# A change to a kernel

A Trainium2 kernel in raw Bass. Each change is traced through the code before it is run; then its result is given, and at the end why.

## The inputs

From the reference program:

~~~python
kernel_name = 'mk_cond_resid_d4_seqx_r8_71c83c'
~~~

The reference program's inputs, by name, type and shape:

~~~text
x: float32 [128, 32, 256]
itok_B_1_198: int32 [128]
itok_Bx257_0_4111: int32 [128, 257]
itok_B_37_3939: int32 [128]
itok_B_0_7: int32 [128]
itok_B_0_6: int32 [128]
L0_cond_weights: float32 [200, 32, 32]
L1_cond_Wq: float32 [256, 256]
L1_cond_Wk: float32 [128, 256]
L1_cond_Wv: float32 [128, 256]
L1_cond_Wo: float32 [256, 256]
L1_cond_q_norm_scale: float32 [32]
L1_cond_k_norm_scale: float32 [32]
L1_cond_k_blocks: float32 [4112, 4, 16, 32]
L1_cond_v_blocks: float32 [4112, 4, 16, 32]
L2_cond_weights: float32 [8, 32, 32]
L3_cond_W: float32 [256, 256]
L3_cond_A: float32 [8, 16, 256]
L3_cond_Bm: float32 [8, 256, 16]
L3_cond_scalings: float32 [8]
~~~

## The kernel

This version passes the check below. Parts that the changes do not touch are left out, as marked.

~~~python
import math
from contextlib import ExitStack
import concourse.bass as bass
from concourse import mybir
def cond_resid_kernel(
    nc, x, cond, table, kvlen, subj, adapt, w0, wq, wk, wv, wo, qscale, kscale, k_blocks, v_blocks, w2, w3, a3, b3, s3, out
):
    f32, bf16, i32 = mybir.dt.float32, mybir.dt.bfloat16, mybir.dt.int32
    ALU = mybir.AluOpType
    ACT = mybir.ActivationFunctionType
    AX = mybir.AxisListType
    B, C, T = x.shape
    NBLK = table.shape[1]
    POOL_BLOCKS, G, BLOCK, HD = k_blocks.shape
    H = wq.shape[0] // HD
    HPG = H // G
    KVD = G * HD
    WINDOW = 128
    W = 11
    WP = 12
    KEYS = W * BLOCK
    GB = 8
    ROWS = GB * W
    NG = B // GB
    TB = 128 // C
    NT = B // TB
    NS = (C + BLOCK - 2) // BLOCK + 1
    NW = NS * B
    HB = BLOCK // 2
    HK = HB * W
# ... lines 31 to 37 left out
    x_t = x.rearrange("(n b) c t -> n (b c) t", b=TB)
    out_t = out.rearrange("(n b) c t -> n (b c) t", b=TB)
    k_old = k_blocks.rearrange("n g o d -> n (g o d)")
    v_old = v_blocks.rearrange("n g o d -> n (g o d)")
# ... lines 42 to 47 stand in the diff
    new_rows = new_d.rearrange("(s b o) c -> s b (o c)", b=B, o=BLOCK)
    ctx = ExitStack()
    with ctx:
        def sb(name, shape, dt=f32):
            return ctx.enter_context(nc.sbuf_tensor(name, shape, dt))
        def sem(name):
            return ctx.enter_context(nc.semaphore(name))
# ... lines 55 to 58 left out
        qs = [room[:, vg_at + GB * 2 * KVD + T * i:vg_at + GB * 2 * KVD + T * i + T] for i in range(2)]
# ... lines 60 to 66 left out
        wnat = room[:, 0:20 * 128].rearrange("p (i d) -> p i d", i=20)
# ... lines 68 to 71 left out
        wpick = [room[:, pick_at:pick_at + C * C], proom[:, 0:C * C]]
        kv = room[:, vg_at:vg_at + 8 * 2 * KVD].rearrange("p (u c) -> p u c", u=8)
        x1s = [vroom[:, T * u:T * u + T] for u in range(4)]
# ... lines 75 to 82 left out
        q1s = [eroom[:, T * i:T * i + T] for i in range(6)]
# ... lines 84 to 86 left out
        ident = sb("ident", [128, 128])
        ones = sb("ones", [128, 128])
        iota_i = sb("iota_i", [128, NW], i32)
        iota = sb("iota", [128, NW])
        key_i = sb("key_i", [128, KEYS], i32)
        keypos = sb("keypos", [128, KEYS], bf16)
        part_i = sb("part_i", [128, 1], i32)
        part = sb("part", [128, 6])
# ... lines 95 to 98 left out
        of_group = sb("of_group", [128, NG])
# ... lines 100 to 104 left out
        subj_i = sb("subj_i", [128, 1], i32)
# ... lines 106 to 134 left out
        g_idx = sb("g_idx", [128, 4], i32)
        spread = sb("spread", [128, 3, 128])
        gspread = sb("gspread", [128, 2, GB, W])
# ... lines 138 to 144 stand in the diff
        gain = sb("gain", [128, 2, HD])
        ngain = sb("ngain", [128, 2, HD])
# ... lines 147 to 149 left out
        wqT = sb("wqT", [128, 2, T])
        woT = sb("woT", [128, HPG, T])
        w3T = sb("w3T", [128, 2, T])
        abT = sb("abT", [128, 2, T])
        bd = sb("bd", [128, NT, 128])
        old = [sb(f"old{i}", [128, 2, G * BLOCK * HD]) for i in range(2)]
        new = [sb(f"new{i}", [128, BLOCK, 2, KVD]) for i in range(2)]
        xin = [sb(f"xin{i}", [128, T]) for i in range(4)]
        kn = sb("key_norm", [128, 2, 8, H])
        rp = sb("rp", [128, 5, T])
# ... lines 160 to 173 stand in the diff
            if n < 4:
# ... lines 175 to 187 stand in the diff
        ps = [ps_u[i // 2][:, i % 2, :] for i in range(4)] + [
            ctx.enter_context(nc.psum_tensor(f"bank{i}", [128, 512], f32)) for i in range(4, 8)]
        ps_t, ps_o, ps_m = ps[4], ps[5], [ps[6], ps[7]]
        NORM_AT = TB * HPG * C
        s_len, s_tab, s_cond, s_subj, s_adapt = (sem(n) for n in ("len_in", "table_in", "cond_in", "subj_in", "adapt_in"))
# ... lines 193 to 199 stand in the diff
        s_vst = [sem(f"values_out{i}") for i in range(2)]
        s_vin = [sem(f"values_in{i}") for i in range(2)]
        s_spill = [sem(f"x1_out{i}") for i in range(4)]
        s_x1 = [sem(f"x1_in{i}") for i in range(4)]
        s_bg = [sem(f"base_in{i}") for i in range(4)]
# ... lines 205 to 211 stand in the diff
        s_cchain = sem("constant_made")
        s_dset = sem("setup_op")
        s_wrow, s_later, s_places, s_relay, s_reads = (sem(n) for n in ("wrow_ps", "later_ps", "positions_ps", "relay_ps", "reads_ps"))
        s_wt, s_wtc, s_trig, s_perm, s_w3i = (sem(n) for n in ("weights_turned", "weights_copied", "trig_ready", "base_permuted", "w3_plus_i"))
        s_crow, s_woh = sem("crow_ps"), sem("wo_by_head")
        s_zero, s_zfill = sem("zeros_made"), sem("second_blocks_zeroed")
        s_order = [sem(f"old_reordered{i}") for i in range(2)]
        s_gix = [sem("old_index_staged"), sem("new_index_staged")]
        s_sq, s_kms, s_sqrt, s_krope, s_qp = (
            sem(n) for n in ("keys_squared", "key_ms_ready", "key_root_ready", "key_rope_op", "q_projected"))
        s_look, s_passed, s_sp_passed = sem("slot_looked_up"), sem("pool_passed"), sem("sync_passed")
        s_l0, s_xtc, s_tr1, s_kvp, s_kvc, s_qc, s_x1c = (
            sem(n) for n in ("l0_done", "x1T_copied", "x1_turned", "kvq_projected", "kv_copied", "q_copied", "x1_copied"))
# ... lines 225 to 228 left out
        s_oc, s_pen1, s_pen, s_qrd = (sem(n) for n in ("oT_copied", "pen_distance", "pen_ready", "q_roped"))
# ... lines 230 to 232 left out
        mark = {}
# ... lines 234 to 257 left out
        for k in range(-8, LAST + 1):
            for step in fin_step(k) + prep_steps(k):
                bank = int(step[0][1]) % 2 if step in FIRST_KEYS else BANK[step[0]]
# ... lines 261 to 267 stand in the diff
            return tile - 2
# ... lines 269 to 285 left out
        def reordered_piece(i, which, piece):
            at = slice(4 * piece, 4 * piece + 4)
            return (new[i][0:ROWS, at, which, :].rearrange("p o (g d) -> p g o d", g=G),
                    old[i][0:ROWS, which, :].rearrange("p (g o d) -> p g o d", g=G, o=BLOCK)[:, :, at, :])
# ... lines 290 to 313 left out
        def _(dve):
            v = nc.vector
            done = [0]
            def put(ins):
                done[0] += 1
                ins.then_inc(s_dset, 1)
# ... lines 320 to 486 left out
            def rotate(src, cos_t, sin_t, index, i, parts=(0, 1)):
# ... lines 488 to 503 left out
                if 1 in parts:
# ... lines 505 to 507 left out
                    v.tensor_tensor(rp[:, 3 + i, :], rp[:, 1, :], rp[:, 2, :], ALU.add).then_inc(s_rope, 1)
            def scale_by_rstd(dst, dst_sem, index, i):
                outer, inner = dst.shape[1:3]
                dve.wait_ge(s_rope, ROPE * index + ROPE)
                dve.wait_ge(s_rstd, index + 1)
                per_head = rms[:, i, 2, :].rearrange("p (a h) -> p a h", a=outer).unsqueeze(3).broadcast_to([128, outer, inner, HD])
# ... lines 514 to 520 stand in the diff
                v.scalar_tensor_tensor(pick[:, :], iota[:, 0:NBLK], slots[:, NS + w:NS + w + 1], tab[:, :], ALU.is_equal, ALU.mult,
                                       accum_out=blk[:, NS + w:NS + w + 1]).then_inc(s_look, 1)
            def look_up_owner(w):
# ... lines 524 to 529 stand in the diff
            def source_of(i):
                return keys_of(i) if i < NT // 2 else q1s[i - NT // 2].rearrange("p (g h d) -> p g h d", g=G, d=HD)
            def rope_tables(i):
                which, tiles = (1, slice(2 * i, 2 * i + 2)) if i < NT // 2 else (0, slice(i - NT // 2, i - NT // 2 + 1))
                return ctab[:, which, tiles, :], stab[:, which, tiles, :]
            kops = [0]
            def kop(ins):
                kops[0] += 1
                ins.then_inc(s_krope, 1)
# ... lines 539 to 545 stand in the diff
                    def shaped(ap):
# ... lines 547 to 558 left out
                if cur is not None:
                    kwait(reduced)
                    v.tensor_scalar(kn[:, j, 1, :], kn[:, j, 0, :], 1.0 / HD, EPS, ALU.mult, ALU.add).then_inc(s_kms, 1)
                    kop(v.tensor_tensor(shaped(rp[:, 1, :]), src, over_heads(cos_t, 0, HD), ALU.mult))
                if prev is not None:
                    kwait(inverse)
# ... lines 565 to 572 stand in the diff
                if cur is not None:
                    rotated = kop(v.tensor_tensor(shaped(rp[:, 2, :])[:, :, :, HALF:HD], src[:, :, :, 0:HALF], over_heads(sin_t, HALF, HD), ALU.mult))
# ... lines 575 to 582 stand in the diff
                        dve.wait_ge(s_kr, cur - 1)
                    added = kop(v.tensor_tensor(rp[:, 3 + j, :], rp[:, 1, :], rp[:, 2, :], ALU.add))
                if prev is not None:
                    y = kn[:, i, 6, :]
                    kwait(better)
                    if prev < NT // 2:
                        dst, dst_sem = keys_of(prev), s_kr
                    else:
                        n = prev - NT // 2
                        kwait(kop(v.tensor_scalar(kn[:, i, 7, :], y, -0.5, None, ALU.mult)))
                        dst, dst_sem, y = qr[n][:, :].rearrange("p (h g d) -> p g h d", g=G, d=HD), s_qrd, kn[:, i, 7, :]
# ... lines 594 to 601 stand in the diff
                       ctab[:, 0, bass.ds(at, 1), :], stab[:, 0, bass.ds(at, 1), :], rope_of_tile(at), n % 2, parts)
            def scale_queries(it, n):
                scale_by_rstd(qr[n % 2][:, :].rearrange("p (h g d) -> p g h d", g=G, d=HD), s_qrd, rope_of_tile(4 * it + n), n % 2)
            def look_up_reads():
                dve.wait_ge(s_look, 2 * W)
                put(v.tensor_scalar(rtmp[:, 0, :], hits[:, 0:W], 0.0, SKIP, ALU.is_gt, ALU.mult))
                put(v.tensor_scalar(rtmp[:, 1, :], hits[:, 0:W], 0.0, SKIP, ALU.is_equal, ALU.mult))
                settled()
                put(v.tensor_tensor(rd[:, 0, :], rtmp[:, 0, :], blk[:, NS:NS + W], ALU.add))
                put(v.scalar_tensor_tensor(rd[:, 1, :], hits[:, 0:W], -1.0, rtmp[:, 1, :], ALU.add, ALU.add))
                settled()
                for j in range(2):
                    for f in range(GB):
                        put(v.tensor_scalar(gspread[:, j, f, :], rd[:, j, :], in_group[:, f:f + 1], None, ALU.mult))
                dve.wait_ge(s_adapt, 16)
                put(v.tensor_copy(cf[:, 2:3], adapt_i[:, :]))
                settled()
                put(v.tensor_scalar(adiag[:, :], ident[:, :], cf[:, 2:3], None, ALU.mult))
# ... lines 620 to 658 stand in the diff
                v.tensor_scalar(pens[:, tiles, :], pens[:, tiles, :], (WINDOW / 2.0) ** 2, None, ALU.is_gt).then_inc(s_pen, 1)
# ... lines 660 to 725 left out
        def _(pool):
# ... lines 727 to 740 left out
            def pick_weights(i, s_idx, idx, w):
                pool.wait_ge(s_idx, 16)
                pool.indirect_dma_start(out=wpick[i][:, :], out_offset=None, in_=w.rearrange("s c d -> s (c d)"),
                                        in_offset=bass.IndirectOffsetOnAxis(ap=idx[:, 0:1], axis=0),
                                        bounds_check=w.shape[0] - 1, oob_is_err=False).then_inc(s_pick[i], 16)
# ... lines 746 to 761 left out
            sel_v = mask_sel[:, :, :].rearrange("p s (f h t) -> p (s f) h t", h=HPG, t=C)
            make(pool.affine_select(out=sel_v, in_=sel_v, compare_op=ALU.not_equal, fill=NEG, base=0,
# ... lines 764 to 779 stand in the diff
                pool.wait_ge(s_ms, index + 1)
                pool.tensor_tensor(out=rms[:, i, 2, :], in0=rms[:, i, 1, :], in1=halfpow[:, :], op=ALU.pow).then_inc(s_rstd, 1)
            def scatter_pair(p):
                pool.wait_ge(s_kr, p + 1)
                past_waits()
                for n in (2 * p, 2 * p + 1):
                    landed = s_scat[n] if n < 8 else s_scat_mid if n < 24 else s_scat_end
# ... lines 787 to 806 left out
            def gather_new(i, g2, reordered):
                stage_index(i, 1, g2)
                pool.wait_ge(s_gix[1], g2 - 1)
                pool.wait_ge(s_order[i], reordered)
                past_waits()
                fetch_new(i, g_idx[0:ROWS, 2 * i + 1:2 * i + 2])
            pool.wait_ge(s_dset, mark["tokens"])
            pool.wait_ge(s_zfill, 16)
            for i in range(2):
# ... lines 816 to 826 stand in the diff
            for u in range(8):
                pool.wait_ge(s_scat[u], 16)
            pool.wait_ge(s_scat_end, 16 * 8)
            for i in range(2):
# ... lines 831 to 836 stand in the diff
                b = 16 * it + k
# ... lines 838 to 849 left out
        def _(sp):
            column = "(b u) -> b u"
            sp.dma_start(kvlen_i[:, :], kvlen.rearrange(column, u=1)).then_inc(s_len, 16)
            sp.dma_start(cond_i[:, :], cond.rearrange(column, u=1)).then_inc(s_cond, 16)
            sp.dma_start(table_i[:, :], table).then_inc(s_tab, 16)
            sp.dma_start(subj_i[:, :], subj.rearrange(column, u=1)).then_inc(s_subj, 16)
            for u in range(4):
# ... lines 857 to 876 stand in the diff
                sp.wait_ge(s_gnew[i], 16 * fills + 16)
                past_waits()
                sp.dma_start(v_d[g2, :, :].rearrange("(r o) c -> r o c", o=BLOCK), new[i][0:ROWS, :, 1, :]).then_inc(s_vst[i], 16)
            def load_values(i, fills, g2, freed):
                sp.wait_ge(s_vst[i], 16 * fills + 16)
                if freed is not None:
                    past_waits()
                    sp.wait_ge(s_pv, freed)
                past_waits()
                by_key = v_d[g2, :, :].rearrange("(f w o c) d -> o w f (c d)", f=GB, w=W, c=2)
# ... lines 887 to 905 stand in the diff
                    if n + 2 < NT:
                        sp.wait_ge(s_rope, ROPE * rope_of_tile(4 * it + n) + ROPE)
                        past_waits()
                        sp.dma_start(qs[n % 2][:, :], q_d[4 * it + n + 2, :, :]).then_inc(s_q[n % 2], 16)
# ... lines 910 to 926 left out
        def _(act):
# ... lines 928 to 931 left out
            a.activation(qr[1][:, :], zcol[:, :].broadcast_to([128, T]), ACT.Copy).then_inc(s_zero, 1)
            a.activation(bd[:, :, :].rearrange("p n d -> p (n d)"), zcol[:, :].broadcast_to([128, NT * 128]), ACT.Copy).then_inc(s_bdz, 1)
            act.dma_start(wnat[:, 0:2, :], wk.rearrange(halves, c=2)).then_inc(s_wk, 16)
            act.dma_start(wnat[:, 2:4, :], wv.rearrange(halves, c=2)).then_inc(s_wk, 16)
            act.dma_start(adapt_i[:, :], adapt.rearrange("(b u) -> b u", u=1)).then_inc(s_adapt, 16)
# ... lines 937 to 968 stand in the diff
                if n >= 4:
                    act.wait_ge(s_spill[n % 4], 16 * (n // 4))
                a.activation(x1s[n % 4][:, :], ps[2 + n % 2][:, 0:T], ACT.Copy).then_inc(s_x1c, 1)
            def squares(i, src):
# ... lines 973 to 975 left out
                a.activation(squares_of(i).rearrange("p (a h d) -> p a h d", a=outer, d=HD), src, ACT.Square).then_inc(s_sq, 1)
            def square_keys(p):
                tiles = old_by_tile[:, 2 * p - 8:2 * p - 6, :] if 4 <= p < 12 else kv[:, 2 * p % 8:2 * p % 8 + 2, :]
                act.wait_ge(s_kvc, 2 * p + 2)
                squares(p, tiles[:, :, 0:KVD].rearrange("p a (h d) -> p a h d", d=HD))
# ... lines 981 to 987 stand in the diff
                for r in range(2):
# ... lines 989 to 1041 stand in the diff
                if n == 2:
                    root(NT // 2)
# ... lines 1044 to 1057 stand in the diff
                    if half == 0 and k >= 4:
                        act.wait_ge(s_rec, 8 * it + k // 2 - 1)
                        act.wait_ge(s_pt, 16 * it + k - 2)
                    act.wait_ge(s_max, 16 * it + k + half + 1)
                    for i in range(2):
                        g = 2 * half + i
                        last = a.activation(pex[:, k // 2 % 2, g, :], ps_u[half][:, i, 0:KEYS], ACT.Exp,
# ... lines 1065 to 1109 left out
        def _(pe):
            mm, turn_over = nc.tensor.matmul, nc.tensor.transpose
            def turn_weights(i, bank):
                o = bank[:, :].rearrange("p (c o) -> p c o", c=2)
                for c in range(2):
                    for r in range(2):
                        dst = o[:, c, 128 * r:128 * r + 128]
                        if i == 0:
                            src = wnat[:, 2 * r + c, :]
                        elif i == 2:
                            src = wnat[:, 2 * r + c, :]
                        elif i == 4:
                            src = wnat[:, 16 + 2 * c + r, :]
                        else:
                            src = wnat[:, 4 * i + 2 * r + c, :]
                        last = turn_over(dst, src, ident[:, :])
                last.then_inc(s_wt, 1)
            def row_in_every_partition(s_done):
                mm(ps[6][:, 0:NW], ones[:, :], diag[:, :, :].rearrange("p s b -> p (s b)"), start=True, stop=True).then_inc(s_done, 1)
            def relay(rows, bank):
                for at, i in enumerate(rows):
                    last = mm(bank[:, NT * at:NT * at + NT], spread[:, i, :], of_tile[:, :], start=True, stop=True)
                return last
            pe.wait_ge(s_cchain, cmark_ones)
            pe.wait_ge(s_dset, mark["diag"])
            row_in_every_partition(s_wrow)
            pe.wait_ge(s_dset, mark["positions"])
# ... lines 1137 to 1164 stand in the diff
                pe.wait_ge(s_xtc, n + 1)
                if n >= 2:
# ... lines 1167 to 1169 left out
                for c in range(2):
                    last = turn_over(ps[2 + n % 2][:, 128 * c:128 * c + 128], xT[:, c, :], ident[:, :])
# ... lines 1172 to 1176 left out
            for n in range(NT):
# ... lines 1178 to 1180 left out
                if n == 0:
                    pe.wait_ge(s_dset, mark["owner"])
                    row_in_every_partition(s_crow)
                if n == 7:
# ... lines 1185 to 1205 stand in the diff
                if i >= 4:
                    pe.wait_ge(s_qc, i - 3)
                xT = x1T_tile(n)
# ... lines 1209 to 1221 stand in the diff
            pe.wait_ge(s_pen, 2)
# ... lines 1223 to 1340 left out
~~~

## The check

Each version is built for the chip and then run in the instruction-level simulator with its race detector on. The run must end, and the outputs must be finite and agree with the reference within bounds. A version can fail by a data race, a semaphore race, a deadlock, NaN or inf, wrong values, a read of memory that it has not written, or a refusal by the build. The simulator fills memory that was never written with NaN and refuses most reads of bytes that still belong to an earlier tile. The race detector takes semaphore waits and drains, with what follows from them, as order. Queue order serves between TensorE's matmuls and transposes, except in the row-tile case below; on another engine it does not order a compute instruction's write after an earlier compute instruction's read, whatever the distance. It also counts as data races, when nothing orders them, two engines on one PSUM bank and 32-partition quadrant, reads included; two matmuls from different row tiles of one tiling mode into one bank and quadrant; and two Pool instructions in which different Q7 cores both read or both write the same 16 partitions, the cores being counted from each operand's start partition. A wait on an engine's compute instruction covers its earlier compute instructions. Most reads of SBUF or PSUM bytes last written under another tensor's name are refused, padding included.

## Change 1, to the kernel above

~~~diff
--- before.py
+++ after.py
@@ -42,6 +42,7 @@
     q_d = nc.dram_tensor("q_spill", [NT, 128, T], f32, kind="Internal").ap()
     v_d = nc.dram_tensor("values_by_group", [NG, ROWS * BLOCK, KVD], f32, kind="Internal").ap()
     x1_d = nc.dram_tensor("x1_spill", [NT, 128, T], f32, kind="Internal").ap()
+    w0_d = nc.dram_tensor("w0_picked", [B, C * C], f32, kind="Internal").ap()
     w2_d = nc.dram_tensor("w2_picked", [B, C * C], f32, kind="Internal").ap()
     new_d = nc.dram_tensor("written_blocks", [NW * BLOCK, 2 * KVD], f32, kind="Internal").ap()
     new_blocks = new_d.rearrange("(n o) c -> n (o c)", o=BLOCK)
@@ -138,7 +139,7 @@
         tok_idx = sb("tok_idx", [128, NT], i32)
         tok_pos = sb("tok_pos", [128, NT])
         tok_off = sb("tok_off", [128, NT])
-        rd_idx = sb("rd_idx", [128, 2, NG], i32)
+        rd_idx = sb("rd_idx", [128, 2, NG + 1], i32)
         adiag = sb("adiag", [128, 128])
         amask = sb("amask", [128, B])
         scal_col = sb("scal_col", [128, 1])
@@ -160,14 +161,23 @@
         rms = sb("rms", [128, 2, 3, H])
         qr = [sb(f"qr{i}", [128, T]) for i in range(2)]
         qT = [sb(f"qT{i}", [128, GB, HPG, C]) for i in range(2)]
-        pens = sb("pens", [128, NT, KEYS], bf16)
+        pens_room = sb("pens_room", [128, NT * KEYS // 2])
+        pens = pens_room[:, :].bitcast(bf16).rearrange("p (n k) -> p n k", k=KEYS)
         nmax = sb("nmax", [128, 2, G])
         rsum = sb("rsum", [128, 2, G])
         rrec = sb("rrec", [128, 2, G])
         rrep = sb("rrep", [128, 2, G * HD])
         norm = [sb(f"norm{i}", [128, TB * HPG * C]) for i in range(2)]
         old_by_tile = old[1][:, :, :].rearrange("p j (u c) -> p (j u) c", c=2 * KVD)
-        new_by_tile = [new[i][:, :, :, :].rearrange("p o k c -> p o (k c)") for i in range(2)]
+        new_by_tile = new[1][:, :, :, :].rearrange("p o k c -> p o (k c)")
+        X_AHEAD = 6
+        x_ahead = [qT[i][:, :, :, :].rearrange("p f h t -> p (f h t)")[:, T * j:T * j + T] for i in range(2) for j in range(2)] + [
+            norm[i][:, :] for i in range(2)]
+        def x_tile(n):
+            if 4 <= n < 4 + X_AHEAD:
+                return x_ahead[n - 4]
+            return xin[n if n < 4 else (n - X_AHEAD) % 4][:, :]
+        IN_PENS = NT * KEYS // 2 // T
         def kv_tile(n):
             return old_by_tile[:, n - 8, :] if 8 <= n < 24 else kv[:, n % 8, :]
         def x1T_tile(n):
@@ -175,13 +185,17 @@
                 home = troom[:, T * n:T * n + T]
             elif n < 8:
                 home = vroom[:, T * n:T * n + T]
+            elif n < 8 + IN_PENS:
+                home = pens_room[:, T * (n - 8):T * (n - 8) + T]
             else:
-                home = new_by_tile[(n - 8) // 16][:, (n - 8) % 16, :]
+                home = new_by_tile[:, n - 8 - IN_PENS, :]
             return home.rearrange("p (c t) -> p c t", c=2)
-        QUERIES = list(range(8, 24)) + list(range(4)) + list(range(24, NT)) + list(range(4, 8))
-        spilled = [n for n in QUERIES if n >= 2]
+        QUERIES = list(range(8, NT)) + list(range(8))
+        spilled = [n for n in QUERIES if n >= 4]
+        spill_room = q1s[2:6] + [xin[u][:, :] for u in range(4)] + x1s
+        SPILLS = 12
         def q1_tile(n):
-            return q1s[n] if n < 2 else q1s[2 + spilled.index(n) % 4]
+            return q1s[n] if n < 2 else qs[n - 2] if n < 4 else spill_room[spilled.index(n) % SPILLS]
         def squares_of(i):
             return rp[:, 0, :] if i % 2 == 0 else qr[0][:, :]
         ps_u = [ctx.enter_context(nc.psum_tensor(f"score_banks{i}", [128, 2, 512], f32)) for i in range(2)]
@@ -193,7 +207,9 @@
         s_gain, s_scal = sem("gain_in"), sem("scal_in")
         s_wk, s_wq, s_wo, s_w3, s_ab = (sem(n) for n in ("wkv_in", "wq_in", "wo_in", "w3_in", "ab_in"))
         s_pick = [sem("w0_picked_in"), sem("w2_picked_in")]
-        s_pickw, s_w0t, s_bdc = sem("w2_picked_out"), sem("w0_turned"), sem("w0_copied")
+        s_pickw = [sem("w0_picked_out"), sem("w2_picked_out")]
+        s_bd0 = [sem(f"bd0_part{i}_in") for i in range(4)]
+        s_xahead, s_permd = sem("x_ahead_in"), sem("last_base_permuted")
         s_bd2, s_bdz = sem("bd2_in"), sem("bd_zeroed")
         s_xin = [sem(f"x_in{i}") for i in range(4)]
         s_q = [sem(f"q_in{i}") for i in range(2)]
@@ -205,7 +221,7 @@
         s_bs = [sem(f"base_out{i}") for i in range(2)]
         s_scat = [sem(f"tokens_out{i}") for i in range(8)]
         s_scat_mid, s_scat_end = sem("tokens_out_8_to_23"), sem("tokens_out_24_to_31")
-        s_qsp = [sem(f"q_out{i}") for i in range(4)]
+        s_qsp = [sem(f"q_out{i}") for i in range(SPILLS)]
         s_gold = [sem(f"old_in{i}") for i in range(2)]
         s_gnew = [sem(f"new_in{i}") for i in range(2)]
         s_out = [sem(f"out_done{i}") for i in range(2)]
@@ -261,7 +277,7 @@
                 place[step] = (bank, served[bank])
                 served[bank] += 1
         PER_LOOP = [16, 12]
-        LOOPS = B // 16 - 3
+        LOOPS = B // 16 - 2
         EARLY = 4
         ROPE = 6
         def rope_of_tile(tile):
@@ -514,7 +530,8 @@
                 v.tensor_tensor(dst, rp[:, 3 + i, :].rearrange("p (a h d) -> p a h d", a=outer, d=HD), per_head, ALU.mult).then_inc(dst_sem, 1)
             def first_pieces(i):
                 dve.wait_ge(s_gold[i], 32)
-                dve.wait_ge(s_qp, 1 + QUERIES.index((23, NT - 1)[i]))
+                if i == 1:
+                    dve.wait_ge(s_qp, 1 + QUERIES.index(NT - 1))
                 for piece in range(4):
                     v.tensor_copy(*reordered_piece(i, 0, piece)).then_inc(s_order[i], 1)
             def look_up_block(w):
@@ -524,6 +541,10 @@
                 dve.wait_ge(s_look, 2 * w + 1)
                 v.scalar_tensor_tensor(hjunk[:, :], wrow[:, :], blk[:, NS + w:NS + w + 1], crow[:, :], ALU.is_equal, ALU.mult,
                                        accum_out=hits[:, w:w + 1]).then_inc(s_look, 1)
+            def permute_last_base(j):
+                dve.wait_ge(s_bg[2 + j], 16)
+                v.tensor_copy(new[1][:, :, j, :].rearrange("p o (g d) -> p g o d", g=G),
+                              old[1][:, j, :].rearrange("p (g o d) -> p g o d", g=G, o=BLOCK)).then_inc(s_permd, 1)
             def keys_of(p):
                 tiles = old_by_tile[:, 2 * p - 8:2 * p - 6, :] if 4 <= p < 12 else kv[:, 2 * p % 8:2 * p % 8 + 2, :]
                 return tiles[:, :, 0:KVD].rearrange("p a (h d) -> p a h d", d=HD)
@@ -539,7 +560,7 @@
                 return kops[0]
             def kwait(upto):
                 dve.wait_ge(s_krope, upto)
-            def rope_step(cur, prev, lookup=None):
+            def rope_step(cur, prev, lookups=()):
                 if cur is not None:
                     j, src = cur % 2, source_of(cur)
                     outer, inner = src.shape[1:3]
@@ -565,8 +586,6 @@
                     once = kop(v.tensor_tensor(kn[:, i, 4, :], kn[:, i, 1, :], kn[:, i, 3, :], ALU.mult))
                 if cur is not None:
                     kop(v.tensor_tensor(shaped(rp[:, 2, :])[:, :, :, 0:HALF], src[:, :, :, HALF:HD], over_heads(sin_t, 0, HALF), ALU.mult))
-                elif lookup is not None:
-                    look_up_block(lookup)
                 if prev is not None:
                     kwait(once)
                     twice = kop(v.tensor_tensor(kn[:, i, 5, :], kn[:, i, 4, :], kn[:, i, 3, :], ALU.mult))
@@ -575,8 +594,6 @@
                 if prev is not None:
                     kwait(twice)
                     better = kop(v.scalar_tensor_tensor(kn[:, i, 6, :], kn[:, i, 5, :], -3.0, kn[:, i, 3, :], ALU.add, ALU.mult))
-                if cur is not None and lookup is not None:
-                    look_up_block(lookup)
                 if cur is not None:
                     kwait(rotated)
                     if cur >= 2:
@@ -594,8 +611,9 @@
                     a, h = dst.shape[1:3]
                     v.tensor_tensor(dst, rp[:, 3 + i, :].rearrange("p (a h d) -> p a h d", a=a, d=HD),
                                     y.rearrange("p (a h) -> p a h", a=a).unsqueeze(3).broadcast_to([128, a, h, HD]), ALU.mult).then_inc(dst_sem, 1)
-                if lookup is not None:
-                    look_up_owner(lookup)
+                for w in lookups:
+                    look_up_block(w)
+                    look_up_owner(w)
             def rotate_queries(it, n, parts):
                 at = 4 * it + n
                 rotate(qs[n % 2][:, :].rearrange("p (g h d) -> p g h d", g=G, d=HD),
@@ -620,39 +638,44 @@
                 mark["reads"] = done[0]
             def reads_out():
                 dve.wait_ge(s_reads, 1)
-                put(v.tensor_copy(rd_idx[0:ROWS, :, :].rearrange("p j n -> p (j n)"), ps[7][0:ROWS, 0:2 * NG]))
+                put(v.tensor_copy(rd_idx[0:ROWS, :, 0:NG], ps[7][0:ROWS, 0:2 * NG].rearrange("p (j n) -> p j n", j=2)))
+                put(v.tensor_copy(rd_idx[0:ROWS, 0, NG:NG + 1], ps[7][0:ROWS, NG - 1:NG]))
                 mark["second"] = done[0]
                 dve.wait_ge(s_scal, 16)
                 put(v.tensor_scalar(amask[:, :], ps[7][:, 128:128 + B], part[:, 5:6], scal_col[:, :], ALU.is_equal, ALU.mult))
                 mark["amask"] = done[0]
+            LOOKUPS = {2: (0,), 3: (1,), 4: (2,), 5: (3,), 6: (4, 5), 7: (6, 7), 8: (8, 9), 9: (10,)}
             for p in range(NT // 2):
-                rope_step(p, p - 1 if p > 0 else None, lookup=p - 4 if 4 <= p < 4 + W else None)
+                rope_step(p, p - 1 if p > 0 else None, lookups=LOOKUPS.get(p, ()))
                 if p == 0:
                     destinations()
                 if p == 1:
                     shifted_destinations()
-                if p == 4:
+                    for j in range(2):
+                        permute_last_base(j)
+                if p == 3:
                     dve.wait_ge(s_relay, 1)
                     put(v.tensor_copy(tok_idx[:, :], ps[6][:, 0:NT]))
                     mark["tokens"] = done[0]
-                if p == 2:
+                if p == 9:
+                    look_up_reads()
+                if p == 11:
+                    put(v.tensor_copy(keypos[:, :], key_i[:, :]))
+                    reads_out()
+                if p == 12:
                     dve.wait_ge(s_pick[1], 16)
                     put(v.tensor_scalar(wpick[1][:, ::C + 1], wpick[1][:, ::C + 1], 1.0, None, ALU.add))
                     mark["w1"] = done[0]
-                if p == W + 3:
-                    look_up_reads()
-            put(v.tensor_copy(keypos[:, :], key_i[:, :]))
-            reads_out()
             rope_step(None, NT // 2 - 1)
+            first_pieces(0)
             tables(0)
             settled()
-            first_pieces(0)
+            first_pieces(1)
             dve.wait_ge(s_zfill, 16)
             rope_step(NT // 2, None)
             rope_step(NT // 2 + 1, NT // 2)
             rope_step(None, NT // 2 + 1)
             kwait(kops[0])
-            first_pieces(1)
             for half in range(2):
                 tiles = slice(NT // 2 * half, NT // 2 * half + NT // 2)
                 dve.wait_ge(s_pen1, NT // 2 * half + NT // 2)
@@ -764,16 +787,12 @@
                                     pattern=[[-C, TB], [0, HPG], [-1, C]], channel_multiplier=1))
             assert made[0] == cmark_all
             pool.wait_ge(s_dset, mark["base"])
+            pool.wait_ge(s_pickw[0], 16)
             for i in range(2):
                 for j, src in enumerate((k_old, v_old)):
                     pool.indirect_dma_start(out=old[i][:, j, :], out_offset=None, in_=src,
                                             in_offset=bass.IndirectOffsetOnAxis(ap=base_idx[:, i:i + 1], axis=0),
                                             bounds_check=POOL_BLOCKS - 1, oob_is_err=False).then_inc(s_bg[2 * i + j], 16)
-            pick_weights(1, s_subj, subj_i, w2)
-            pool.wait_ge(s_w3, 32)
-            for r in range(2):
-                at = wnat[:, 12 + 3 * r, :]
-                pool.tensor_tensor(out=at, in0=at, in1=ident[:, :], op=ALU.add).then_inc(s_w3i, 1)
             def past_waits():
                 pool.sem_inc(s_passed, 1)
             def rstd(index, i):
@@ -816,11 +835,13 @@
                 pool.wait_ge(s_bs[i], 16)
             for p in range(NT // 2):
                 scatter_pair(p)
-                if p == 14:
+                if p == 0:
+                    pick_weights(1, s_subj, subj_i, w2)
+                if p == 8:
                     pool.wait_ge(s_dset, mark["second"])
                     past_waits()
                     fetch_old(0, rd_idx[0:ROWS, 0, 0:1])
-                if p == 15:
+                if p == 14:
                     pool.wait_ge(s_scat_mid, 16 * 16)
                     past_waits()
                     fetch_old(1, rd_idx[0:ROWS, 0, 1:2])
@@ -831,6 +852,11 @@
                 pool.wait_ge(s_order[i], 8)
                 past_waits()
                 fetch_new(i, rd_idx[0:ROWS, 1, i:i + 1])
+                if i == 0:
+                    pool.wait_ge(s_w3, 32)
+                    for r in range(2):
+                        at = wnat[:, 12 + 3 * r, :]
+                        pool.tensor_tensor(out=at, in0=at, in1=ident[:, :], op=ALU.add).then_inc(s_w3i, 1)
             for i in range(2):
                 fetch_old(i, rd_idx[0:ROWS, 0, i + 2:i + 3])
             def slot(it, k):
@@ -857,20 +883,35 @@
                 sp.dma_start(xin[u][:, :], x_t[u, :, :]).then_inc(s_xin[u], 16)
             def past_waits():
                 sp.sem_inc(s_sp_passed, 1)
+            def load_bd(w_d, part, landed):
+                tiles = slice(part * NT // 4, part * NT // 4 + NT // 4)
+                by_tile = w_d.rearrange("(n f) (c d) -> f c n d", f=TB, d=C)
+                for f in range(TB):
+                    sp.dma_start(bd[C * f:C * f + C, tiles, C * f:C * f + C], by_tile[f, :, tiles, :]).then_inc(landed, 16)
+            sp.wait_ge(s_dset, mark["w0"])
+            sp.dma_start(w0_d, wpick[0][:, :]).then_inc(s_pickw[0], 16)
+            sp.wait_ge(s_bdz, 1)
+            sp.wait_ge(s_pickw[0], 16)
+            for part in range(4):
+                load_bd(w0_d, part, s_bd0[part])
             for n in range(NT):
-                u = n % 4
-                if n + 4 < NT:
+                later = n + 4 + X_AHEAD if n < 4 else n + 4
+                if 4 + X_AHEAD <= later < NT:
                     sp.wait_ge(s_l0, n + 1)
-                    sp.dma_start(xin[u][:, :], x_t[n + 4, :, :]).then_inc(s_xin[u], 16)
+                    sp.dma_start(x_tile(later), x_t[later, :, :]).then_inc(s_xin[(later - X_AHEAD) % 4], 16)
                 sp.wait_ge(s_x1c, n + 1)
-                sp.dma_start(x1_d[n, :, :], x1s[u][:, :]).then_inc(s_spill[u], 16)
-                if n == 5:
+                sp.dma_start(x1_d[n, :, :], x1s[n % 4][:, :]).then_inc(s_spill[n % 4], 16)
+                if 12 <= n < 16:
+                    at, w, s_w = ((8, wo, s_wo), (12, w3, s_w3))[n // 2 % 2]
+                    rows = w[128 * (n % 2):128 * (n % 2) + 128, :]
+                    sp.dma_start(wnat[:, at + 2 * (n % 2):at + 2 * (n % 2) + 2, :], rows.rearrange("o (c d) -> o c d", c=2)).then_inc(s_w, 16)
+                if n == 16:
+                    sp.dma_start(wnat[:, 16:18, :], a3.rearrange("a r (c d) -> (a r) c d", c=2)).then_inc(s_ab, 16)
                     for c in range(2):
                         sp.dma_start(wnat[:, 18 + c, :].rearrange("p (a r) -> p a r", a=NA),
                                      b3[:, 128 * c:128 * c + 128, :].rearrange("a o r -> o a r")).then_inc(s_ab, 16)
-                if n == 12:
-                    sp.wait_ge(s_dset, mark["w1"])
-                    sp.dma_start(w2_d, wpick[1][:, :]).then_inc(s_pickw, 16)
+            sp.wait_ge(s_dset, mark["w1"])
+            sp.dma_start(w2_d, wpick[1][:, :]).then_inc(s_pickw[1], 16)
             for u in range(2):
                 sp.sem_inc(s_out[u], 16)
             def store_values(i, fills, g2):
@@ -887,19 +928,24 @@
                 for o in range(HB):
                     sp.dma_start(vg[i][W * o:W * o + W, :, :, :].rearrange("p f c d -> p f (c d)"), by_key[o]).then_inc(s_vin[i], 16)
             for i, n in enumerate(QUERIES):
-                if i == NT - 4:
-                    store_values(0, 0, 0)
-                if n >= 2:
-                    sp.wait_ge(s_qc, i + 1)
-                    sp.dma_start(q_d[n, :, :], q1_tile(n)).then_inc(s_qsp[spilled.index(n) % 4], 16)
-            load_values(0, 0, 0, None)
+                sp.wait_ge(s_qc, i + 1)
+                if n >= 4:
+                    slot_of = spilled.index(n) % SPILLS
+                    sp.dma_start(q_d[n, :, :], q1_tile(n)).then_inc(s_qsp[slot_of], 16)
+                elif n >= 2:
+                    sp.sem_inc(s_q[n - 2], 16)
+            store_values(0, 0, 0)
+            for u in range(SPILLS):
+                sp.wait_ge(s_qsp[u], 16 * len(spilled[u::SPILLS]))
             for u in range(4):
-                sp.wait_ge(s_qsp[u], 16 * len(spilled[u::4]))
                 sp.wait_ge(s_spill[u], 16 * (NT // 4))
-            for i in range(2):
-                sp.dma_start(qs[i][:, :], q_d[i + 2, :, :]).then_inc(s_q[i], 16)
             for u in range(4):
                 sp.dma_start(xin[u][:, :], x1_d[u, :, :]).then_inc(s_x1[u], 16)
+            load_values(0, 0, 0, None)
+            sp.wait_ge(s_pickw[1], 16)
+            by_tile = w2_d.rearrange("(n f) (c d) -> f c n d", f=TB, d=C)
+            for f in range(TB):
+                sp.dma_start(bd[C * f:C * f + C, :, C * f:C * f + C], by_tile[f]).then_inc(s_bd2, 16)
             def slot(it, k):
                 grp = k // 8 + 1
                 for n in rotated_tiles(k - 2):
@@ -937,32 +983,30 @@
             act.dma_start(gain[:, 0, :], qscale.partition_broadcast(128)).then_inc(s_gain, 16)
             act.dma_start(gain[:, 1, :], kscale.partition_broadcast(128)).then_inc(s_gain, 16)
             act.dma_start(scal_col[:, :], s3.rearrange("(a u) -> a u", u=1).broadcast_to([NA, RANK])).then_inc(s_scal, 16)
-            for at, w, s_w in ((4, wq, s_wq), (8, wo, s_wo), (12, w3, s_w3)):
-                for r in range(2):
-                    rows = w[128 * r:128 * r + 128, :]
-                    act.dma_start(wnat[:, at + 2 * r:at + 2 * r + 2, :], rows.rearrange(halves, c=2)).then_inc(s_w, 16)
-            act.dma_start(wnat[:, 16:18, :], a3.rearrange("a r (c d) -> (a r) c d", c=2)).then_inc(s_ab, 16)
-            act.wait_ge(s_zero, 1)
-            act.dma_start(new_rows[1].rearrange("b (o c) -> b o c", c=T), qr[1][:, :].unsqueeze(1).broadcast_to([128, BLOCK, T])).then_inc(s_zfill, 16)
+            for n in range(4, 4 + X_AHEAD):
+                act.dma_start(x_tile(n), x_t[n, :, :]).then_inc(s_xahead, 16)
+            for r in range(2):
+                rows = wq[128 * r:128 * r + 128, :]
+                act.dma_start(wnat[:, 4 + 2 * r:6 + 2 * r, :], rows.rearrange(halves, c=2)).then_inc(s_wq, 16)
             def copy_weights(i, dst, src):
                 act.wait_ge(s_wt, i + 1)
                 a.activation(dst[:, :, :].rearrange("p c o -> p (c o)"), src[:, :], ACT.Copy).then_inc(s_wtc, 1)
-            def permute_base(i, j):
-                act.wait_ge(s_bg[2 * i + j], 16)
-                a.activation(new[i][:, :, j, :].rearrange("p o (g d) -> p g o d", g=G),
-                             old[i][:, j, :].rearrange("p (g o d) -> p g o d", g=G, o=BLOCK), ACT.Copy).then_inc(s_perm, 1)
-                if j == 1:
-                    act.wait_ge(s_perm, 2 * i + 2)
-                    act.dma_start(new_rows[(0, NS - 1)[i]], new[i][:, :, :, :].rearrange("p o k c -> p (o k c)")).then_inc(s_bs[i], 16)
+            def permute_first_base(j):
+                act.wait_ge(s_bg[j], 16)
+                a.activation(new[0][:, :, j, :].rearrange("p o (g d) -> p g o d", g=G),
+                             old[0][:, j, :].rearrange("p (g o d) -> p g o d", g=G, o=BLOCK), ACT.Copy).then_inc(s_perm, 1)
+            def store_base(i, permuted):
+                act.wait_ge(permuted, 2)
+                act.dma_start(new_rows[(0, NS - 1)[i]], new[i][:, :, :, :].rearrange("p o k c -> p (o k c)")).then_inc(s_bs[i], 16)
             def copy_x1T(n):
                 act.wait_ge(s_l0, n + 1)
-                if n in (8, 24):
-                    act.wait_ge(s_bs[n // 16], 16)
+                if n == 8 + IN_PENS:
+                    act.wait_ge(s_bs[1], 16)
                 a.activation(x1T_tile(n).rearrange("p c t -> p (c t)"), ps[n % 2][:, 0:T], ACT.Copy).then_inc(s_xtc, 1)
             def copy_kv_x1(n):
                 act.wait_ge(s_kvp, n + 1)
                 if n == 8:
-                    act.wait_ge(s_perm, 4)
+                    act.wait_ge(s_permd, 2)
                 if n >= 24:
                     act.wait_ge(s_scat[n - 24], 16)
                 a.activation(kv_tile(n), ps[4 + n % 2][:, 0:2 * KVD], ACT.Copy).then_inc(s_kvc, 1)
@@ -981,7 +1025,9 @@
             def root(i):
                 act.wait_ge(s_kms, i + 1)
                 a.activation(kn[:, i % 2, 2, :], kn[:, i % 2, 1, :], ACT.Sqrt).then_inc(s_sqrt, 1)
-            BASE_AFTER = {0: (0, 1), 1: (1, 0), 2: (1, 1)}
+            SQUARES_AFTER = {2 * p + 3: (p,) for p in range(NT // 2 - 2)}
+            SQUARES_AFTER[NT - 2] = (NT // 2 - 2,)
+            SQUARES_AFTER[NT - 1] = (NT // 2 - 1,)
             def regroup_wo():
                 act.wait_ge(s_wo, 32)
                 act.wait_ge(s_wt, 1)
@@ -989,53 +1035,72 @@
                     a.activation(wnat[:, 2 * r:2 * r + 2, :].rearrange("p h (g d) -> p h g d", g=G),
                                  wnat[:, 8 + 2 * r:10 + 2 * r, :].rearrange("p b c -> p (b c)").rearrange("p (g h d) -> p h g d", g=G, h=HPG),
                                  ACT.Copy).then_inc(s_woh, 1)
-            LATE_WEIGHTS = {8: (1, wqT, ps[7]), 12: (2, woT, ps[6]), 14: (3, w3T, ps[7]), 16: (4, abT, ps[6])}
             copy_weights(0, wkvT, ps[0])
-            act.wait_ge(s_bdz, 1)
-            for half in range(2):
-                act.wait_ge(s_w0t, half + 1)
-                for f in range(TB):
-                    rows = slice(C * f, C * f + C)
-                    a.activation(bd[rows, :, C * f + C // 2 * half:C * f + C // 2 * half + C // 2],
-                                 ps[2 + half][rows, :].rearrange("p (d n) -> p n d", d=C // 2), ACT.Copy).then_inc(s_bdc, 1)
+            copy_x1T(0)
             act.wait_ge(s_dset, mark["angles"])
             a.activation(trig[:, 1, :, :], trig[:, 0, :, :], ACT.Sin).then_inc(s_trig, 1)
-            copy_x1T(0)
             act.wait_ge(s_trig, 1)
             a.activation(trig[:, 0, :, :], trig[:, 0, :, :], ACT.Sin, scale=0.5).then_inc(s_trig, 1)
             act.wait_ge(s_trig, 2)
             a.activation(trig[:, 0, :, :], trig[:, 0, :, :], ACT.Square).then_inc(s_trig, 1)
             act.wait_ge(s_trig, 3)
             a.activation(trig[:, 0, :, :], trig[:, 0, :, :], ACT.Copy, scale=-2.0, bias=1.0).then_inc(s_trig, 1)
-            permute_base(0, 0)
+            act.wait_ge(s_zero, 1)
+            act.dma_start(new_rows[1].rearrange("b (o c) -> b o c", c=T), qr[1][:, :].unsqueeze(1).broadcast_to([128, BLOCK, T])).then_inc(s_zfill, 16)
             for n in range(NT):
                 if n + 1 < NT:
                     copy_x1T(n + 1)
                 copy_kv_x1(n)
-                if n % 2 == 1:
-                    square_keys(n // 2)
-                    if n > 2:
-                        root(n // 2 - 1)
-                if n in BASE_AFTER:
-                    permute_base(*BASE_AFTER[n])
-                if n == 5:
-                    regroup_wo()
-                if n in LATE_WEIGHTS:
-                    copy_weights(*LATE_WEIGHTS[n])
+                for p in SQUARES_AFTER.get(n, ()):
+                    square_keys(p)
+                    if p > 0:
+                        root(p - 1)
+                if n == 1:
+                    permute_first_base(0)
+                if n == 2:
+                    permute_first_base(1)
+                    store_base(0, s_perm)
+                if n == 6:
+                    store_base(1, s_permd)
+                if n == 8:
+                    copy_weights(1, wqT, ps[7])
             root(NT // 2 - 1)
             def first_pieces(i):
                 act.wait_ge(s_gold[i], 32)
                 for piece in range(4):
                     a.activation(*reordered_piece(i, 1, piece), ACT.Copy).then_inc(s_order[i], 1)
-            by_tile = w2_d.rearrange("(n f) (c d) -> f c n d", f=TB, d=C)
+            def regroup_wo():
+                act.wait_ge(s_wo, 32)
+                act.wait_ge(s_wt, 1)
+                for r in range(2):
+                    a.activation(wnat[:, 2 * r:2 * r + 2, :].rearrange("p h (g d) -> p h g d", g=G),
+                                 wnat[:, 8 + 2 * r:10 + 2 * r, :].rearrange("p b c -> p (b c)").rearrange("p (g h d) -> p h g d", g=G, h=HPG),
+                                 ACT.Copy).then_inc(s_woh, 1)
+            def band(n):
+                a.activation(pens[:, n, :], keypos[:, :], ACT.Square, bias=tok_off[:, n:n + 1]).then_inc(s_pen1, 1)
+            def bands_after(i):
+                return range(2 * (i - IN_PENS), 2 * (i - IN_PENS) + 2) if IN_PENS <= i < IN_PENS + NT // 2 else ()
             for i, n in enumerate(QUERIES):
                 act.wait_ge(s_qp, i + 1)
-                if n >= 2 and spilled.index(n) >= 4:
-                    act.wait_ge(s_qsp[spilled.index(n) % 4], 16 * (spilled.index(n) // 4))
+                if n >= 4:
+                    served_before, slot_of = divmod(spilled.index(n), SPILLS)
+                    if served_before > 0:
+                        act.wait_ge(s_qsp[slot_of], 16 * served_before)
+                    elif slot_of >= 8:
+                        act.wait_ge(s_spill[slot_of - 8], 16 * (NT // 4))
                 a.activation(q1_tile(n), ps[i % 4][:, 0:T], ACT.Copy).then_inc(s_qc, 1)
                 if i == 0:
                     act.wait_ge(s_dset, mark["second"])
-                a.activation(pens[:, i, :], keypos[:, :], ACT.Square, bias=tok_off[:, i:i + 1]).then_inc(s_pen1, 1)
+                for tile in bands_after(i):
+                    band(tile)
+                if i in (1, 3, 5, 7):
+                    if i == 1:
+                        act.wait_ge(s_gold[0], 32)
+                    a.activation(*reordered_piece(0, 1, i // 2), ACT.Copy).then_inc(s_order[0], 1)
+                if i == 9:
+                    regroup_wo()
+                if n == NT - 1:
+                    first_pieces(1)
                 if n < 2:
                     act.wait_ge(s_qc, i + 1)
                     squares(NT // 2 + n, q1s[n].rearrange("p (g h d) -> p g h d", g=G, d=HD))
@@ -1044,14 +1109,8 @@
                 if n == 3:
                     root(NT // 2 + 1)
                     a.activation(exp_of_zero[:, :], zcol[:, :], ACT.Exp)
-                if n == 11:
-                    act.wait_ge(s_pickw, 16)
-                    for f in range(TB):
-                        act.dma_start(bd[C * f:C * f + C, :, C * f:C * f + C], by_tile[f]).then_inc(s_bd2, 16)
-                if n == 23:
-                    first_pieces(0)
-                if n == NT - 1:
-                    first_pieces(1)
+            for i, dst, src in ((2, woT, ps[6]), (3, w3T, ps[7]), (4, abT, ps[5])):
+                copy_weights(i, dst, src)
             V_PIECES = {4: (0,), 5: (1,), 6: (2,), 7: (3,)}
             def exponentials(it, k, half):
                 if 0 <= k < B:
@@ -1137,28 +1196,27 @@
             relay((1, 2), ps[5]).then_inc(s_places, 1)
             pe.wait_ge(s_wk, 32)
             turn_weights(0, ps[0])
-            pe.wait_ge(s_dset, mark["w0"])
-            for half in range(2):
-                for d in range(C // 2):
-                    for f in range(TB):
-                        last = mm(ps[2 + half][C * f:C * f + C, NT * d:NT * d + NT], wpick[0][:, C // 2 * half + d::C], ident[:, f::TB],
-                                  start=True, stop=True)
-                last.then_inc(s_w0t, 1)
             pe.wait_ge(s_dset, mark["same"])
             for s in range(NS):
                 for t in range(NS):
                     last = mm(ps[7][:, s * (BLOCK + 1):(s + 1) * (BLOCK + 1)], same[:, t, 128 * s:128 * s + 128], valid[:, t, :],
                               start=(t == 0), stop=(t == NS - 1))
             last.then_inc(s_later, 1)
-            pe.wait_ge(s_bdc, 2 * TB)
             pe.wait_ge(s_wtc, 1)
             pe.wait_ge(s_dset, mark["placed"])
             def first_stage(n):
-                pe.wait_ge(s_xin[n % 4], 16 * (n // 4) + 16)
+                if n % 8 == 0:
+                    pe.wait_ge(s_bd0[n // 8], 16 * TB)
+                if n < 4:
+                    pe.wait_ge(s_xin[n], 16)
+                elif n < 4 + X_AHEAD:
+                    pe.wait_ge(s_xahead, 16 * X_AHEAD)
+                else:
+                    pe.wait_ge(s_xin[(n - X_AHEAD) % 4], 16 * ((n - X_AHEAD) // 4) + 16)
                 if n >= 2:
                     pe.wait_ge(s_xtc, n - 1)
                 for c in range(2):
-                    last = mm(ps[n % 2][:, 128 * c:128 * c + 128], xin[n % 4][:, 128 * c:128 * c + 128], bd[:, n, :],
+                    last = mm(ps[n % 2][:, 128 * c:128 * c + 128], x_tile(n)[:, 128 * c:128 * c + 128], bd[:, n, :],
                               start=True, stop=True)
                 last.then_inc(s_l0, 1)
             def project(n):
@@ -1185,21 +1243,16 @@
                     pe.wait_ge(s_wq, 32)
                     pe.wait_ge(s_dset, mark["dest"])
                     turn_weights(1, ps[7])
-                if n == 9:
+                if n == 10:
                     pe.wait_ge(s_dset, mark["spread"])
                     relay((0,), ps[6]).then_inc(s_relay, 1)
-                if n == 11:
-                    pe.wait_ge(s_woh, 2)
-                    pe.wait_ge(s_dset, mark["tokens"])
-                    turn_weights(2, ps[6])
-                if n == 13:
-                    pe.wait_ge(s_w3i, 2)
+                if n == 23:
                     pe.wait_ge(s_wtc, 2)
-                    turn_weights(3, ps[7])
-                if n == 15:
-                    pe.wait_ge(s_ab, 48)
-                    pe.wait_ge(s_wtc, 3)
-                    turn_weights(4, ps[6])
+                    pe.wait_ge(s_dset, mark["reads"])
+                    for j in range(2):
+                        mm(ps[7][0:ROWS, NG * j:NG * j + NG], gspread[:, j, :, :].rearrange("p f w -> p (f w)"), of_group[:, :],
+                           start=True, stop=True)
+                    mm(ps[7][:, 128:128 + B], ones[:, :], adiag[:, :], start=True, stop=True).then_inc(s_reads, 1)
             pe.wait_ge(s_kvc, NT)
             pe.wait_ge(s_x1c, NT)
             for i, n in enumerate(QUERIES):
@@ -1209,13 +1262,15 @@
                 for c in range(2):
                     last = mm(ps[i % 4][:, 0:T], xT[:, c, :], wqT[:, c, :], start=(c == 0), stop=(c == 1))
                 last.then_inc(s_qp, 1)
-                if i == 0:
-                    pe.wait_ge(s_wtc, 5)
-                    pe.wait_ge(s_dset, mark["reads"])
-                    for j in range(2):
-                        mm(ps[7][0:ROWS, NG * j:NG * j + NG], gspread[:, j, :, :].rearrange("p f w -> p (f w)"), of_group[:, :],
-                           start=True, stop=True)
-                    mm(ps[7][:, 128:128 + B], ones[:, :], adiag[:, :], start=True, stop=True).then_inc(s_reads, 1)
+            pe.wait_ge(s_woh, 2)
+            pe.wait_ge(s_dset, mark["tokens"])
+            turn_weights(2, ps[6])
+            pe.wait_ge(s_w3i, 2)
+            pe.wait_ge(s_dset, mark["amask"])
+            turn_weights(3, ps[7])
+            pe.wait_ge(s_ab, 48)
+            turn_weights(4, ps[5])
+            pe.wait_ge(s_wtc, 5)
             pe.wait_ge(s_qc, NT)
             pe.wait_ge(s_dset, mark["amask"])
             pe.wait_ge(s_cchain, cmark_all)
~~~

### Trace

1. The diff in order.
   - DRAM gains `w0_d`; `rd_idx` gains a column.
   - `pens` becomes a bf16 view of `pens_room`; x tiles 4 to 9 go to `qT`/`norm`.
   - x1T tiles move into `pens_room` and `new[1]`; `QUERIES`, `spill_room` and `SPILLS` change.
   - Semaphores: `s_pickw` becomes a list; `s_bd0`, `s_xahead`, `s_permd` are added; `s_w0t`, `s_bdc` go; `s_qsp` grows to 12.
   - `LOOPS` goes from `B // 16 - 3` to `B // 16 - 2`.
   - DVE: lookups are regrouped, the last base is permuted there, and marks and `first_pieces` move.
   - Pool: waits `s_pickw[0]`; the w2 pick, old fetches and W3 add move.
   - SP: w0 goes through DRAM into `bd`; the x loads get a new schedule; late weight loads, spills and bd2 loads move.
   - ACT: x-ahead loads, base copies, squares, bands and late weights move.
   - PE: the w0 turn is removed, `first_stage` gets new waits, and `relay`, reads and `turn_weights` move.

2. Sizes. `QUERIES` previously covered 8 to 23 and 24 to NT, scatter waits count 24 to 31, and the base rows have 128 partitions, so B = 128 and NT = 32, giving TB = 4 and C = 32. T = 256 from two 128-column halves. `pens_room` has 32·176/2 = 2816 columns, so `IN_PENS` = 11. x1T tiles 8 to 18 use columns 0 to 2815 exactly; tiles 19 to 31 use indices 0 to 12 of the 16 in `new[1]`. The indices fit.

3. Could a band overwrite an x1T tile still read? `bands_after(11)` is the first non-empty range, after `act.wait_ge(s_qp, 12)`. Queries 0 to 10 are tiles 8 to 18, and TensorE completes matmuls in program order, so all readers in `pens_room` have finished. The last pair is at i = 26, tiles 30 and 31, making 32 `s_pen1` increments. DVE waits for 16 and 32, which matches.

4. Is w0 in `bd` ordered? SP waits `mark["w0"]`, stores to `w0_d`, waits `s_pickw[0]` 16 and `s_bdz`, then issues four DMAs per part. PE waits `s_bd0[n // 8]` for 16·4 = 64, the full count of one part. Four parts have four semaphores, so no partial count can mix. The zeroed off-diagonal blocks come from the same ACT write as before. This closes.

5. Could the rearranged waits make a cycle? At DVE p = 11, `reads_out` needs `s_reads`, which PE gives at n = 23 after `mark["reads"]` from p = 9. Tile p = 9 needs squares that ACT issues after n = 21. Pool's `fetch_old(0)` at p = 8 waits `mark["second"]`, set at DVE p = 11, which needs no scatter of a later pair; the scatter waits for tiles 24 and on are for tokens 0 to 7, already scattered. No cycle appears in the printed lines.

6. Now the x stream. The map is
   `return xin[n if n < 4 else (n - X_AHEAD) % 4][:, :]`
   outside tiles 4 to 9, so tile 10 is slot 0, 13 is slot 3, 14 is slot 0 again. PE waits `16 * ((n - X_AHEAD) // 4) + 16`: tile 10 waits 32, tile 14 waits 48, tile 18 waits 64. That counts one load each for tiles 0, 10, 14, 18 on slot 0.

7. Which loads does SP issue? `later = n + 4 + X_AHEAD if n < 4 else n + 4` under `if 4 + X_AHEAD <= later < NT`.
   - n = 0 to 3: later = 10 to 13, slots 0 to 3, after `s_l0` 1 to 4.
   - n = 4, 5: later = 8, 9, below 10, skipped.
   - n = 6: later = 10, which passes `10 <= 10`, so tile 10 is loaded into `xin[0]` a second time.
   - n = 7, 8, 9: tiles 11, 12, 13 are loaded a second time.
   - n = 10: later = 14, slot 0. n = 27: later = 31, slot 1.
   So slot 0 receives tiles 0, 10, 10, 14, 18 and so on, one more than PE counts.

8. Does any line order the second load of tile 10? At n = 6 SP has waited `s_l0` 7 and `s_x1c` 6. Neither implies that tile 10 was read, since that read is counted by `s_l0` 11. The two DMAs write the same bytes of `xin[0]`.

9. Does the second load also meet the reader? Tile 10's matmuls may start once `s_xin[0]` is 32, which the first load satisfies, while the load issued at n = 6 still writes. The load's wait, `s_l0` 7, does not follow tile 10's read, and PE's wait of 32 does not cover the second load. A write races a TensorE read. Equal bytes do not make them ordered.

10. The count shifts too. After the duplicate lands, `s_xin[0]` is 48, which is what tile 14 waits for. Tile 14's load, issued after `s_l0` 11, would bring it to 64. PE may read `xin[0]` with tile 10 still in it, while tile 14 is being written. The same holds in slots 1 to 3 and for every later tile.

11. Remaining places. Spill slots 4 to 7 reuse `xin`, and `x1s` slots wait `s_spill`. Queries 2 and 3 stay in `qs`, with SP giving `s_q` by `sem_inc` after `s_qc`. The slot code that uses `LOOPS` and the extra `rd_idx` column is left out, so no verdict rests on it.

12. Weighing. The duplicate loads at n = 6 to 9 are issued on every schedule, and nothing orders them against the reads of tiles 10 to 13. The forecast is a data race on `xin`, with a semaphore race on `s_xin` perhaps close behind it and stale values as the later consequence.

Verdict before the run: it fails with a data race (chance of passing: 4 in 100).

### Result

The version failed with a data race.

~~~text
RaceCondition: Single-core race (core 0)
READ(xin0) without proper synchronization with prior op WRITE(xin0) that updates x_in0 to 48, but this READ only waited on x_in0 >= 32. The prior op is SDMA packets on HWDGE queue of SP (qSPDynamicHW) engines 0,1,2,3,4,5,6,7,8,9,10,11,12,13,14,15 (#35 on engine 0).
Prior Instruction I-1880 :  SP DMACopy wait:S[l0_done]>=7 out=[dt.float32@xin0_set:[[256, 128], [1, 256]]] in=[dt.float32@in_x_dram_set+327680:[[256, 128], [1, 256]]] queue=qSPDynamicHW mode=Copy oob_is_err=True cce_op=AluOpType.bypass single_packet=False ant_dge_precooked=True  update:S[x_in0]+=16
Current Instruction I-3528 :  PE Matmult wait:S[x1T_copied]>=9 out=[dt.float32@score_banks0_set:[[1024, 128], [1, 128]]] in=[dt.float32@bd_set+1280:[[4096, 128], [1, 128]], dt.float32@xin0_set:[[256, 128], [1, 128]]] start_tensor_calc=True stop_tensor_calc=True tile_size=(128, 128) tile_position=(0, 0) 
~~~

## Trying a fix

Steps 7 to 9 found this fault. `I-1880`, waiting for `l0_done` 7, is the repeated tile 10 load: source offset 327680 is 10·128·256. It takes `x_in0` to 48, while `I-3528` relies on 32. The guard must leave tiles 10 to 13 to their first loads.

~~~diff
--- before.py
+++ after.py
@@ -897,5 +897,5 @@
             for n in range(NT):
                 later = n + 4 + X_AHEAD if n < 4 else n + 4
-                if 4 + X_AHEAD <= later < NT:
+                if (n < 4 or later >= 8 + X_AHEAD) and later < NT:
                     sp.wait_ge(s_l0, n + 1)
                     sp.dma_start(x_tile(later), x_t[later, :, :]).then_inc(s_xin[(later - X_AHEAD) % 4], 16)
~~~

Tiles 10 to 13 load only at n = 0 to 3, and n = 10 to 27 load tiles 14 to 31. Slot 0 then counts 16, 32, 48, 64 for tiles 0, 10, 14, 18, as `first_stage` expects. Each reload waits for the previous tile's matmuls in its slot, and no load is lost. The risk is a second fault behind this one, in the moved weight loads, the spill slots or the left-out slot code that uses `LOOPS`; the printed waits for the first two appear closed. Chance of passing: 84 in 100.

The patched version passed the check.

The run confirms the new guard: the check passes with tiles 10 to 13 loaded once each, though the patched version was not run on a chip. The patch cures the fault by removing the extra writes and adds no wait. It keeps the six tiles ahead and the early loads of tiles 10 to 13. The forecast's doubt about the left-out code that uses `LOOPS` brought no failure.

## Why change 1 failed

The deciding rule is that a wait for a count does not order a later load outside the count, so such a load must be kept apart from the read by some other order. The duplicate's wait for `s_l0` 7 gives none against tile 10's read. Before the change one formula, `n + 4` under `n + 4 < NT`, named each later tile once, and PE's `16 * (n // 4) + 16` counted those loads.

A chip would be exposed too (not run). Tile 10's duplicate carries equal bytes, but tile 14's wait of 48 is met by that duplicate, so its matmuls may read tile 10. The Trainium skill's DMA page describes stale reads when in-flight DMAs share one semaphore.

The trace in hindsight. The forecast was right. Step 7 decided it, and step 9 foresaw the reported pair. The result settles step 9. It does not report step 8's write pair. It comes from the duplicate loads, so the patched version does not have it. Step 11 left the slot code open because it is omitted; the patched version keeps that code and passes.

To carry over. When a change sends part of a load stream elsewhere and reorders the rest, list the tile each trip loads, check that every tile appears and that any repeat is both counted and ordered, and compare each slot's increments with the reader's wait formula.
